# A change to a kernel

A Trainium2 kernel in raw Bass. Each change is traced through the code before it is run; then its result is given, and at the end why.

## The inputs

From the reference program:

~~~python
kernel_name = 'mk_hybrid_d1_jaxref_r8_e1bbb4'
~~~

The reference program's inputs, by name, type and shape:

~~~text
L0_attn_a_x: float32 [4, 512, 128]
L0_attn_a_Wq: float32 [128, 128]
L0_attn_a_bq: float32 [128]
L0_attn_a_Wk: float32 [128, 128]
L0_attn_a_bk: float32 [128]
L0_attn_a_Wv: float32 [128, 128]
L0_attn_a_bv: float32 [128]
L0_attn_a_Wo: float32 [128, 128]
L0_attn_a_bo: float32 [128]
L0_attn_b_Wqkv_w: float32 [3072, 128]
L0_attn_b_Wqkv_b: float32 [3072]
L0_attn_b_Wo_w: float32 [128, 1024]
L0_attn_b_Wo_b: float32 [128]
L0_attn_b_ghost: float32 [16]
L0_ffn_W_r: float32 [128, 128]
L0_ffn_W_k: float32 [128, 128]
L0_ffn_W_v: float32 [128, 128]
L0_ffn_mu_r: float32 [128]
L0_ffn_mu_k: float32 [128]
~~~

## The kernel

This version passes the check below. Parts that the changes do not touch are left out, as marked.

~~~python
from contextlib import ExitStack
import concourse.bass as bass
from concourse import mybir
F32 = mybir.dt.float32
F32R = mybir.dt.float32r
BF16 = mybir.dt.bfloat16
ALU = mybir.AluOpType
ACT = mybir.ActivationFunctionType
AX_X = mybir.AxisListType.X
P = 128
B = 4
S = 512
TILES = S // P
EPS = 1e-5
FLOAT_MAX = 3.0e38
HEADS = 16
HD_A = P // HEADS
GROUP = 4
GROUPS = HEADS // GROUP
BLK = GROUP * HD_A
SCALE_A = HD_A ** -0.5
STEPS = B * GROUPS
SEGS = 8
# ... lines 24 to 26 left out
MAX_AT = 3 * HD_A
HD_B = 64
PAIRS = HEADS // 2
# ... lines 30 to 37 stand in the diff
    + [(2, b) for b in range(1, B)] + [(3, b) for b in range(B)]
LN_AT = {key: n for n, key in enumerate(LN_ORDER)}
class Chip:
    def __init__(self, nc, ctx):
        self.nc, self.ctx = nc, ctx
    def sb(self, name, shape, dt=F32):
        return self.ctx.enter_context(self.nc.sbuf_tensor(name, shape, dt))
    def sems(self, *names):
        return [self.ctx.enter_context(self.nc.semaphore(n)) for n in names]
def memory(c):
    c.ps = c.ctx.enter_context(c.nc.psum_tensor("ps", [P, 8, 512], F32))
    c.x_res = c.sb("x_res", [P, B * TILES, P])
    c.ident = c.sb("ident", [P, P])
# ... lines 51 to 55 left out
    c.zero = c.sb("zero", [P, 1])
# ... lines 57 to 86 left out
    c.v_a = c.sb("v_a", [P, 2, TILES, HEADS, BLK])
    c.q_stack = c.sb("q_stack", [P, 5, S], F32R)
    c.stack = c.sb("stack", [P, 8, S], F32R)
    c.pre = c.sb("pre", [P, 2, S])
    c.neg_max = c.sb("neg_max", [P, 2, GROUP, TILES])
    c.max_cols = c.sb("max_cols", [P, TILES, GROUP, BLK], F32R)
    c.probs = c.sb("probs", [P, 8, TILES * S])
    c.o_sb = c.sb("o_sb", [P, S])
    c.inv_a = c.sb("inv_a", [P, TILES, GROUP])
    c.a_tok = c.sb("a_tok", [P, TILES, P])
    c.a_chan = c.sb("a_chan", [P, S])
    c.xt = c.sb("xt", [P, S + 1])
    c.v_b = c.sb("v_b", [P, TILES, HEADS * HD_B])
# ... lines 100 to 106 stand in the diff
    c.ka_loaded, c.qa_loaded, c.va_loaded, c.x_loaded, c.boa_loaded, c.woa_loaded = c.sems(
        "ka_loaded", "qa_loaded", "va_loaded", "x_loaded", "boa_loaded", "woa_loaded")
    c.wb_loaded, c.later_loaded, c.out_stored = c.sems("wb_loaded", "later_loaded", "out_stored")
    c.ident_high, = c.sems("ident_high")
    c.w_hi, c.w_lo, c.set_const, c.wb_scaled, c.wb_high, c.wb_low = c.sems(
        "w_hi", "w_lo", "set_const", "wb_scaled", "wb_high", "wb_low")
    c.ln_stats, c.ln_mean, c.ln_eps, c.ln_rstd, c.ln_xn, c.ln_turned = c.sems(
        "ln_stats", "ln_mean", "ln_eps", "ln_rstd", "ln_xn", "ln_turned")
    c.xn_hi_ok, c.xn_lo_ok, c.x_bias = c.sems(
        "xn_hi_ok", "xn_lo_ok", "x_bias")
    c.n_ps, c.n_free, c.t_ps, c.t_free, c.oa_ps, c.oa_sb, c.oa_inv = c.sems(
        "n_ps", "n_free", "t_ps", "t_free", "oa_ps", "oa_sb", "oa_inv")
    c.ka_low, c.ka_ok, c.qa_low, c.qa_ok, c.m_hi, c.m_lo = c.sems(
# ... lines 120 to 129 stand in the diff
        "xt_ok", "dx_ok", "xr_ok", "xk_ok", "r_ps", "k_ps")
    c.r_tanh, c.k_relu, c.kact_ok, c.v_ps, c.gated_ok, c.f_added = c.sems(
        "r_tanh", "k_relu", "kact_ok", "v_ps", "gated_ok", "f_added")
# ... lines 133 to 137 left out
def first_loads_sync(c, sp, d):
    raw_ka, raw_qa, raw_va = raw_weights(c)
    sp.dma_start(c.x_res[:, 0:TILES, :], d["x"][0].rearrange("(t p) d -> p t d", p=P)).then_inc(c.x0_loaded, 16)
    sp.dma_start(raw_ka, d["wka"]).then_inc(c.ka_loaded, 16)
    sp.dma_start(raw_qa, d["wqa"]).then_inc(c.qa_loaded, 16)
    sp.dma_start(raw_va, d["wva"]).then_inc(c.va_loaded, 16)
    sp.dma_start(c.bva[:], d["bva"].partition_broadcast(P)).then_inc(c.bva_loaded, 16)
    sp.dma_start(c.boa[:], d["boa"].partition_broadcast(P)).then_inc(c.boa_loaded, 16)
    sp.dma_start(c.woa[:], d["woa"]).then_inc(c.woa_loaded, 16)
# ... lines 147 to 149 left out
def first_loads_scalar(c, act, d):
    act.dma_start(c.ident[:], d["ident"]).then_inc(c.ident_loaded, 16)
    for dst, src in ((c.bka[:], d["bka"]), (c.low_mask[:], d["low_mask"]), (c.bqa[:], d["bqa"])):
        act.dma_start(dst, src).then_inc(c.bias_loaded, 16)
def set_constants(c, pool):
    pool.memset(c.minus_half[:], -0.5).then_inc(c.set_const, 1)
    pool.memset(c.eps[:], EPS).then_inc(c.set_const, 1)
    pool.memset(c.zero[:], 0.0).then_inc(c.set_const, 1)
    pool.memset(c.xt[:, 0:1], 0.0).then_inc(c.set_const, 1)
    pool.memset(c.max_cols[:].bitcast(F32), 0.0).then_inc(c.set_const, 1)
    pool.memset(c.v_a[:], 0.0).then_inc(c.set_const, 1)
    pool.wait_ge(c.set_const, 6)
    pool.memset(c.v_a[:, :, :, :, HD_A:HD_A + 1], 1.0).then_inc(c.set_const, 1)
# ... lines 163 to 166 left out
def later_loads(c, sp, d):
    n = 0
    for dst, src in ((c.v_b[:].rearrange("p t n -> p (t n)")[:, 0:3 * HEADS * HD_B], d["wb"]),
                     (c.causal_mask[:, S - P:S], d["causal"]), (c.bqkb[:], d["bqkb"])):
        sp.dma_start(dst, src).then_inc(c.wb_loaded, 16)
    for dst, src in ((c.wr[:], d["wr"]), (c.wk[:], d["wk"]), (c.wv[:], d["wv"]), (c.mu[:], d["mu"]),
# ... lines 173 to 175 left out
        sp.dma_start(dst, src).then_inc(c.later_loaded, 16)
        n += 16
    sp.wait_ge(c.later_loaded, n)
def scale_later_weights(c, pool):
# ... lines 180 to 183 left out
    pool.tensor_scalar(raw[:, 0:n_q], raw[:, 0:n_q], SCALE_B, None, ALU.mult).then_inc(c.wb_scaled, 1)
    pool.tensor_scalar(c.bqkb[:, 0, :], c.bqkb[:, 0, :], SCALE_B, None, ALU.mult).then_inc(c.wb_scaled, 1)
    pool.memset(c.causal_mask[:, 0:S - P], 0.0).then_inc(c.wb_scaled, 1)
# ... lines 187 to 207 left out
def ln_normalise(c, dve, l, b):
# ... lines 209 to 211 left out
    for t in range(TILES):
        dve.tensor_scalar(c.xn[:, t, :], c.x_res[:, bass.ds(b * TILES + t, 1), :]
                          .rearrange("p a d -> p (a d)"), c.mean_var[:, t, 0:1], c.rstd[:, t:t + 1],
                          ALU.subtract, ALU.mult).then_inc(c.ln_xn, 1)
def ln_pool(c, pool, l, b):
    k = LN_AT[(l, b)]
    pool.wait_ge(c.ln_mean, nth(k, TILES, TILES))
    pool.tensor_tensor(c.var_eps[:], c.mean_var[:, :, 1], c.eps[:], ALU.add).then_inc(c.ln_eps, 1)
# ... lines 220 to 222 left out
def ln_tensor(c, pe, l, b, bank):
    k = LN_AT[(l, b)]
    for t in range(TILES):
        pe.wait_ge(c.ln_xn, nth(k, TILES, t + 1))
        mm = pe.transpose(c.ps[:, bank, t * P:(t + 1) * P], c.xn[:, t, :], c.ident[:])
# ... lines 228 to 238 left out
class Mixing:
    def __init__(self, c, f, b):
        self.c, self.b, self.l, self.k = c, b, 2 * f + 1, f * B + b
        self.f, self.ln = f, LN_AT[(2 * f + 1, b)]
        if self.k < 2:
            flat, first = c.probs[:].rearrange("p s n -> p (s n)"), 10 * CAUSAL
        else:
            flat, first = c.v_a[:].rearrange("p b t h d -> p (b t h d)"), 0
# ... lines 247 to 256 left out
    def receptance(self, pe, bank, shared=False):
# ... lines 258 to 262 left out
        for t in range(TILES):
            tok = slice(t * P, (t + 1) * P)
            mm = pe.matmul(c.ps[:, bank, tok], self.xr[:, tok], c.wr[:], start=True, stop=True)
        mm.then_inc(c.r_ps, 1)
    def values(self, pe, bank, shared=False):
# ... lines 268 to 271 left out
        for t in range(TILES):
            tok = slice(t * P, (t + 1) * P)
            mm = pe.matmul(c.ps[:, bank, tok], self.k_act[:, tok], c.wv[:], start=True, stop=True)
# ... lines 275 to 281 left out
    def normalise(self, engine):
        ln_normalise(self.c, engine, self.l, self.b)
    def reciprocal(self, pool):
        ln_pool(self.c, pool, self.l, self.b)
# ... lines 286 to 317 left out
    def gate(self, dve, bank):
# ... lines 319 to 322 left out
        dve.scalar_tensor_tensor(out=self.gated, in0=self.tanh_r, scalar=1.0, in1=c.ps[:, bank, :],
                                 op0=ALU.add, op1=ALU.mult).then_inc(c.gated_ok, 1)
    def add(self, dve):
        c, k = self.c, self.k
        dve.wait_ge(c.gated_ok, k + 1)
        x_b = c.x_res[:, self.b * TILES:(self.b + 1) * TILES, :]
        dve.scalar_tensor_tensor(out=x_b, in0=self.gated.rearrange("p (t d) -> p t d", t=TILES),
                                 scalar=0.5, in1=x_b, op0=ALU.mult, op1=ALU.add).then_inc(c.f_added, 1)
    def keep_input(self, act, bank):
# ... lines 332 to 334 left out
        act.activation(c.xt[:, 1:S + 1], c.ps[:, bank, :], ACT.Copy).then_inc(c.xt_ok, 1)
    def receive(self, act, bank):
        c, k = self.c, self.k
        act.wait_ge(c.r_ps, k + 1)
        act.wait_ge(c.gated_ok, k)
        act.activation(self.tanh_r, c.ps[:, bank, :], ACT.Tanh, scale=0.5).then_inc(c.r_tanh, 1)
    def store(self, sp, out):
        sp.wait_ge(self.c.f_added, self.k + 1)
# ... lines 343 to 383 left out
def attention(c, d, out):
    nc, ps = c.nc, c.ps
    LAST = STEPS - 1
    ALL = B * PAIRS
    UNITS_OF_PAIR = 2 * TILES
    flat = c.probs[:].rearrange("p s n -> p (s n)")
# ... lines 390 to 402 left out
    def probs(j, kt):
        return c.probs[:, j, kt * S:(kt + 1) * S]
    def scores_of(s, i):
        return 2 * (i % 2), i // 2
    def turned_of(s, i):
        n = SEGS * s + i - T_FIRST
        if not 0 <= n < T_SEGS:
            return None
        at = n % SEGS
# ... lines 412 to 435 stand in the diff
        b, p = divmod(n, PAIRS)
        return 2 * TILES * b + 2 * sum(1 for v in VALUE_STEPS if v < p)
    def values_for(n):
        b, p = divmod(n, PAIRS)
        return 2 * TILES * b + (TILES if p < PAIRS // 2 else 2 * TILES)
    def value_tile(v):
        return v % TILES, v % (2 * TILES) // TILES
    def wait(engine, sem, count):
        if count > 0:
            engine.wait_ge(sem, count)
    with nc.Block() as block:
        @block.tensor
        def _(pe):
# ... lines 449 to 473 left out
            def project_values(b):
                out = n_slot("V", b)
                for t in range(TILES):
                    tok = slice(t * P, (t + 1) * P)
                    mm = three_passes(pe, out[:, tok], (c.xn_hi[:, tok], c.xn_lo[:, tok]), (c.wva_hi[:], c.wva_lo[:]))
                mm.then_inc(c.n_ps, 1)
# ... lines 480 to 482 left out
            def segment(s, i):
                turned = turned_of(s, i)
                for a in range(2):
                    if s < STEPS:
                        j, qt = scores_of(s, i)
# ... lines 488 to 493 left out
                    if turned is not None:
                        n, g, j, kt = turned
# ... lines 496 to 500 left out
            def turn_maxima(g):
# ... lines 502 to 504 left out
                for qt in range(TILES):
                    mm = pe.matmul(out[:, qt * P:(qt + 1) * P],
                                   c.max_cols[:, qt, :, :].rearrange("p j r -> p (j r)"), c.ident_r[:],
                                   start=False, stop=qt == TILES - 1)
                mm.then_inc(c.t_ps, 1)
            def times_values(g, kt):
# ... lines 511 to 515 left out
                pe.wait_ge(c.t_free, t_done("T", SEGS * g + 2 * kt + 1, 1))
                for j in range(GROUP):
                    mm = pe.matmul(ps[BLK * j:BLK * (j + 1), 7, :],
                                   c.v_a[:, b % 2, kt, GROUP * (g % GROUPS) + j, :], probs(j, kt),
                                   start=(kt == 0), stop=(kt == TILES - 1))
                mm.then_inc(c.oa_ps, 1)
            def turn_output(g):
                pe.wait_ge(c.oa_sb, g + 1)
                out = n_slot("O", g)
                for qt in range(TILES):
                    mm = pe.transpose(out[:, qt * P:(qt + 1) * P], c.o_sb[:, qt * P:(qt + 1) * P], c.ident[:])
                mm.then_inc(c.n_ps, 1)
            def turn_batch(b):
                pe.wait_ge(c.n_free, n_done("O", GROUPS * b + GROUPS - 1))
                out = ps[:, t_bank(("A", b)), :] if b == B - 1 else t_slot("A", b)
                for t in range(TILES):
                    mm = pe.transpose(out[:, t * P:(t + 1) * P], c.a_tok[:, t, :], c.ident[:])
                mm.then_inc(c.t_ps, 1)
            def output_product(b):
                pe.wait_ge(c.t_free, t_done("A", b))
                out = n_slot("W", b)
                for t in range(TILES):
                    mm = pe.matmul(out[:, t * P:(t + 1) * P], c.a_chan[:, t * P:(t + 1) * P], c.woa[:],
                                   start=True, stop=True)
                mm.then_inc(c.n_ps, 1)
            def step(s):
# ... lines 542 to 577 left out
            def project_b(n, which, bank, done):
                col = which * HEADS * HD_B + (n % PAIRS) * P
                three_passes(pe, ps[:, bank, :], (c.wb_hi[:, col:col + P], c.wb_lo[:, col:col + P]),
                             (c.xn_hi[:], c.xn_lo[:])).then_inc(done, 1)
            def scores(n, i):
                w = (i + 1) * P
                q = slice(i * P, (i + 1) * P)
                if i == 0:
                    pe.wait_ge(c.qb_lo, n + 1)
                    pe.wait_ge(c.kb_lo, n + 1)
                wait(pe, c.s_exp, UNITS_OF_PAIR * n + 2 * i - 2)
                for q_part, k_part in ((0, 2), (1, 2), (0, 3)):
                    for a in range(2):
                        rows = slice(HD_B * a, HD_B * (a + 1))
                        mm = pe.matmul(ps[:, 2 * (i % 2) + a, 0:w], part(n, q_part)[rows, q],
# ... lines 593 to 657 stand in the diff
                turn_output(s - 3)
                segment(s, 1)
# ... lines 660 to 692 left out
                pe.wait_ge(c.qb_lo, 1)
# ... lines 694 to 697 left out
                pe.wait_ge(c.gated_ok, 2)
                pe.wait_ge(c.r_tanh, 2)
            def step_b(n):
                b, p = divmod(n, PAIRS)
                following = p + 1 < PAIRS
                ahead = p + 1 == PAIRS and b + 1 < B
# ... lines 704 to 712 left out
                if n == 7:
                    pe.wait_ge(c.gated_ok, B)
                if following:
                    project_b(n + 1, 0, 7, c.qb_ps)
                if ahead:
                    ln_tensor(c, pe, 2, b + 1, 7)
                if n == 1:
                    pe.wait_ge(c.n_free, n_done("W", B - 1))
# ... lines 721 to 750 stand in the diff
                scores(n, 3)
                if n == 0:
# ... lines 753 to 763 stand in the diff
                    mix[3].turn_input(pe, 7)
                if n == 4:
# ... lines 766 to 770 left out
                if p in VALUE_STEPS:
                    for v in (0, 1):
                        project_values_b(n, values_before(n) + v)
                if p == OUT_STEP and b > 0:
# ... lines 775 to 788 left out
            for s in range(STEPS):
                step(s)
# ... lines 791 to 830 stand in the diff
            mix[7].receptance(pe, 0)
            mix[7].values(pe, 1)
        @block.vector
        def _(dve):
            def maxima(s, i):
                j, qt = scores_of(s, i)
                if i == 0 and s >= 2:
                    dve.wait_ge(c.m_lo, s - 1)
                for a in range(2):
                    dve.wait_ge(c.n_ps, n_done("N", s, i, a))
                    dve.tensor_reduce(c.neg_max[:, s % 2, j + a, qt:qt + 1], ps[:, n_bank(("N", s, i, a)), :], AX_X,
                                      ALU.max, negate=True).then_inc(c.n_free, 1)
            def divide(g):
                at = BLK * (g % GROUPS)
                o = ps[:, n_bank(("O", g)), :].rearrange("p (t j d) -> p t j d", t=TILES, j=GROUP)
                dve.wait_ge(c.n_ps, n_done("O", g))
                dve.reciprocal(c.inv_a[:], o[:, :, :, HD_A]).then_inc(c.oa_inv, 1)
# ... lines 848 to 850 left out
                dve.tensor_tensor(c.a_tok[:, :, at:at + BLK].rearrange("p t (j d) -> p t j d", j=GROUP),
                                  o[:, :, :, 0:HD_A],
                                  c.inv_a[:].rearrange("p t (j a) -> p t j a", a=1)
                                  .broadcast_to([P, TILES, GROUP, HD_A]), ALU.mult).then_inc(c.n_free, 1)
            def keep_values(b):
# ... lines 856 to 858 left out
                dve.tensor_tensor(c.v_a[:, b % 2, :, :, 0:HD_A],
                                  ps[:, n_bank(("V", b)), :].rearrange("p (t h d) -> p t h d", t=TILES, h=HEADS),
                                  c.bva[:].rearrange("p (a h d) -> p a h d", a=1, h=HEADS)
                                  .broadcast_to([P, TILES, HEADS, HD_A]), ALU.add).then_inc(c.n_free, 1)
# ... lines 863 to 872 left out
            def stack_first_q():
                dve.wait_ge(c.t_free, t_done("Q", 0))
                dve.tensor_scalar(q_low(0), c.pre[:, 1, :], c.low_mask[:, 1:2], None, ALU.mult).then_inc(c.qa_low, 1)
# ... lines 876 to 878 left out
            def step(s):
# ... lines 880 to 896 left out
            def low(n, which, hi_ready, done, bank=7):
                dve.wait_ge(hi_ready, n + 1)
                dve.scalar_tensor_tensor(out=part(n, 2 * which + 1), in0=ps[:, bank, :],
                                         scalar=c.bqkb[:, which, n % PAIRS:n % PAIRS + 1],
                                         in1=part(n, 2 * which).bitcast(F32),
                                         op0=ALU.add, op1=ALU.subtract).then_inc(done, 1)
            def maxima_b(n, i):
                w = (i + 1) * P
                dve.wait_ge(c.s_ps, TILES * n + i + 1)
                if i == 0:
                    wait(dve, c.s_exp, UNITS_OF_PAIR * (n - PAIRS + 1))
                for a in range(2):
                    h = (2 * n + a) % HEADS
                    s = ps[:, 2 * (i % 2) + a, 0:w]
# ... lines 911 to 921 stand in the diff
                dve.tensor_tensor(c.den_b[:], c.sum_b[:, heads, :],
# ... lines 923 to 930 stand in the diff
                dve.wait_ge(c.vb_ps, v + 1)
                wait(dve, c.ob_ps, PAIRS * b if half else PAIRS * b - PAIRS // 2)
                dve.tensor_tensor(c.v_b[:, kt, half * S:(half + 1) * S], ps[:, 4 + v % 2, :],
                                  c.bvb[:, half * S:(half + 1) * S], ALU.add).then_inc(c.vb_ok, 1)
            def add_output_b(b, t):
# ... lines 936 to 938 left out
                dve.tensor_tensor(x_t, ps[:, 4 + t % 2, 0:P], x_t, ALU.add).then_inc(c.b_added, 1)
            def input_low_b(b, bank=7):
                dve.wait_ge(c.xn_hi_ok, B + b + 1)
                dve.tensor_tensor(c.xn_lo[:], ps[:, bank, :], c.xn_hi[:].bitcast(F32), ALU.subtract)\
                   .then_inc(c.xn_lo_ok, 1)
            def last_steps():
# ... lines 945 to 959 left out
                input_low_b(0, 2)
                low(0, 0, c.qb_hi, c.qb_lo, 2)
                mix[1].gate(dve, 1)
                mix[1].add(dve)
                low(0, 1, c.kb_hi, c.kb_lo, 2)
                mix[2].statistics(dve)
            def step_b(n):
                b, p = divmod(n, PAIRS)
                following = p + 1 < PAIRS
                ahead = p + 1 == PAIRS and b + 1 < B
# ... lines 970 to 983 stand in the diff
                    mix[2].mixed(dve)
# ... lines 985 to 992 stand in the diff
                if p + 2 == PAIRS and b + 1 < B:
                    dve.wait_ge(c.f_added, b + 2)
                    ln_statistics(c, dve, 2, b + 1)
                maxima_b(n, 2)
                if following:
# ... lines 998 to 1010 stand in the diff
                    for v in (0, 1):
                        keep_values_b(values_before(n) + v)
# ... lines 1013 to 1016 left out
                if n == 2:
                    mix[3].normalise(dve)
                if n == 6:
                    mix[3].gate(dve, 7)
                    mix[3].add(dve)
# ... lines 1022 to 1026 left out
            dve.tensor_copy(c.ident_r[:], c.ident[:]).then_inc(c.ident_high, 1)
# ... lines 1028 to 1041 left out
            dve.wait_ge(c.set_const, 7)
            for s in range(STEPS):
                step(s)
# ... lines 1045 to 1064 stand in the diff
            mix[4].gate(dve, 1)
            mix[5].mixed(dve)
            mix[4].add(dve)
            add_output_b(B - 1, 0)
            add_output_b(B - 1, 1)
            mix[6].normalise(dve)
# ... lines 1071 to 1073 left out
            mix[5].add(dve)
# ... lines 1075 to 1085 left out
        def _(act):
# ... lines 1087 to 1096 left out
            def set_maxima(g):
                act.wait_ge(c.t_ps, t_done("M", g))
                act.activation(q_turned(g), ps[:, t_bank(("M", g)), :], ACT.Copy).then_inc(c.t_free, 1)
            def exponentials(s, i):
                turned = turned_of(s, i)
                if turned is None:
                    return
                n, g, j, kt = turned
                if g >= 1:
                    act.wait_ge(c.oa_ps, TILES * (g - 1) + kt + 1)
# ... lines 1107 to 1110 left out
            def keep_output(g):
# ... lines 1112 to 1114 left out
                act.activation(c.o_sb[:], ps[:, 7, :], ACT.Copy).then_inc(c.oa_sb, 1)
            def keep_turned(b):
# ... lines 1117 to 1119 left out
                act.activation(c.a_chan[:], ps[:, t_bank(("A", b)), :], ACT.Copy).then_inc(c.t_free, 1)
            def input_high(b):
# ... lines 1122 to 1125 left out
                act.activation(c.xn_hi[:], ps[:, t_bank(("LN", b)), :], ACT.Copy).then_inc(c.xn_hi_ok, 1)
            def step(s):
# ... lines 1128 to 1150 left out
            def high(n, which, ps_ready, done, bank=7):
                act.wait_ge(ps_ready, n + 1)
                wait(act, c.s_ps, TILES * (n - 1))
                act.activation(part(n, 2 * which), ps[:, bank, :], ACT.Identity,
                               bias=c.bqkb[:, which, n % PAIRS:n % PAIRS + 1]).then_inc(done, 1)
            def exponentials_b(n, i):
# ... lines 1157 to 1180 stand in the diff
                    act.wait_ge(c.t_ps, t_done("Q", LAST))
                    act.wait_ge(c.n_ps, n_done("V", B - 1))
                else:
                    act.wait_ge(c.vb_ps, 2 * TILES * b)
                    act.wait_ge(c.kb_ps, PAIRS * b)
                act.activation(c.xn_hi[:], ps[:, bank, :], ACT.Copy).then_inc(c.xn_hi_ok, 1)
            def last_steps():
# ... lines 1188 to 1205 left out
                high(0, 0, c.qb_ps, c.qb_hi, 2)
# ... lines 1207 to 1210 left out
                high(0, 1, c.kb_ps, c.kb_hi, 2)
                keep_output(s - 2)
            def step_b(n):
                b, p = divmod(n, PAIRS)
# ... lines 1215 to 1239 stand in the diff
                exponentials_b(n, 3)
                if n == 1:
                    mix[2].rectify_and_square(act, 6)
# ... lines 1243 to 1255 left out
                keep_q(n)
            for s in range(STEPS):
                step(s)
# ... lines 1259 to 1276 stand in the diff
            mix[6].rectify_and_square(act, 1)
            mix[6].receive(act, 0)
            mix[7].keep_input(act, 0)
            mix[7].rectify_and_square(act, 1)
            mix[7].receive(act, 0)
        @block.sync
# ... lines 1283 to 1288 stand in the diff
        @block.gpsimd
        def _(pool):
            def split_maxima(g):
# ... lines 1292 to 1309 left out
            def stack_q(n):
# ... lines 1311 to 1315 left out
                pool.tensor_tensor(q_stack(n), c.pre[:, 1, :], q_low(n).bitcast(F32), ALU.subtract)\
                    .then_inc(c.qa_ok, 1)
            def step(s):
                b, g = divmod(s, GROUPS)
                if s >= 1:
                    split_maxima(s - 1)
                if s == 3:
                    scale_later_weights(c, pool)
                if 4 <= s < 7:
                    split_later_weights(c, pool, s - 4)
                if g == 1 and b + 1 < B:
                    ln_pool(c, pool, 0, b + 1)
# ... lines 1328 to 1334 left out
                if s == LAST - 1:
                    mix[0].reciprocal(pool)
                    mix[0].normalise(pool)
                if s == LAST:
# ... lines 1339 to 1350 stand in the diff
            stack_k(0)
            stack_k(1)
# ... lines 1353 to 1355 left out
            for s in range(STEPS):
                step(s)
# ... lines 1358 to 1361 left out
            mix[1].squared(pool)
            mix[2].reciprocal(pool)
# ... lines 1364 to 1379 stand in the diff
    with ExitStack() as ctx:
        c = Chip(nc, ctx)
# ... lines 1382 to 1384 left out
def kernel(**inputs):
# ... lines 1386 to 1395 left out
    rows = np.arange(P)
# ... lines 1397 to 1422 left out
~~~

## The check

Each version is built for the chip and then run in the instruction-level simulator with its race detector on. The run must end, and the outputs must be finite and agree with the reference within bounds. A version can fail by a data race, a semaphore race, a deadlock, NaN or inf, wrong values, a read of memory that it has not written, or a refusal by the build. The simulator fills memory that was never written with NaN and refuses most reads of bytes that still belong to an earlier tile. The race detector takes semaphore waits and drains, with what follows from them, as order. Queue order serves between TensorE's matmuls and transposes, except in the row-tile case below; on another engine it does not order a compute instruction's write after an earlier compute instruction's read, whatever the distance. It also counts as data races, when nothing orders them, two engines on one PSUM bank and 32-partition quadrant, reads included; two matmuls from different row tiles of one tiling mode into one bank and quadrant; and two Pool instructions in which different Q7 cores both read or both write the same 16 partitions, the cores being counted from each operand's start partition. A wait on an engine's compute instruction covers its earlier compute instructions. Most reads of SBUF or PSUM bytes last written under another tensor's name are refused, padding included.

## Change 1, to the kernel above

~~~diff
--- before.py
+++ after.py
@@ -30,8 +30,11 @@
 SCALE_B = HD_B ** -0.5
 CAUSAL = TILES * (TILES + 1) // 2 * P
 ROW_AT = [P * i * (i + 1) // 2 for i in range(TILES + 1)]
-COL_AT = [sum((TILES - k) * P for k in range(n)) for n in range(TILES + 1)]
-UNITS = [(0,), (1,), (2, 3)]
+SQ = 32
+QUADS = P // SQ
+SLOTS = 13
+RUN = 2 * SLOTS * SQ
+BLOCKS_IN = 16 * QUADS * QUADS
 def nth(b, per, n):
     return max(b * per + n, 0)
 LN_ORDER = [(0, b) for b in range(B)] + [(1, 0), (1, 1), (2, 0), (1, 2), (1, 3)] \
@@ -100,7 +103,8 @@
     c.neg_max_b = c.sb("neg_max_b", [P, HEADS, TILES])
     c.sum_b = c.sb("sum_b", [P, HEADS, TILES])
     c.den_b = c.sb("den_b", [P, 2, TILES])
-    c.inv_b = c.sb("inv_b", [P, 2, TILES])
+    c.inv_b = c.sb("inv_b", [P, 4, 2, TILES])
+    c.out_more = c.sb("out_more", [P, 3, S])
 def semaphores(c):
     c.x0_loaded, c.ident_loaded, c.bias_loaded, c.bva_loaded = c.sems(
         "x0_loaded", "ident_loaded", "bias_loaded", "bva_loaded")
@@ -120,10 +124,12 @@
         "ka_low", "ka_ok", "qa_low", "qa_ok", "m_hi", "m_lo")
     c.vb_ps, c.vb_ok, c.qb_ps, c.qb_hi, c.qb_lo, c.kb_ps = c.sems(
         "vb_ps", "vb_ok", "qb_ps", "qb_hi", "qb_lo", "kb_ps")
-    c.kb_hi, c.kb_lo, c.s_ps, c.s_max, c.s_exp, c.xp_ps = c.sems(
-        "kb_hi", "kb_lo", "s_ps", "s_max", "s_exp", "xp_ps")
-    c.xp_act, c.xp_dve, c.den_ok, c.inv_ok, c.p_normal = c.sems(
-        "xp_act", "xp_dve", "den_ok", "inv_ok", "p_normal")
+    c.kb_hi, c.kb_lo, c.s_ps, c.s_max, c.s_exp = c.sems(
+        "kb_hi", "kb_lo", "s_ps", "s_max", "s_exp")
+    c.den_ok, c.inv_ok, c.r_turned, c.r_sb, c.o_normal = c.sems(
+        "den_ok", "inv_ok", "r_turned", "r_sb", "o_normal")
+    c.wide_ok, = c.sems("wide_ok")
+    c.squares_ok, c.even_in, c.odd_in = c.sems("squares_ok", "even_in", "odd_in")
     c.ob_ps, c.ob_sb, c.wob_ps, c.b_added = c.sems(
         "ob_ps", "ob_sb", "wob_ps", "b_added")
     c.xt_ok, c.dx_ok, c.xr_ok, c.xk_ok, c.r_ps, c.k_ps = c.sems(
@@ -412,24 +418,22 @@
         return n, n // SEGS, 2 * (at % 2), at // 2
     def part(n, which):
         return c.stack[:, 4 * ((n + 1) % 2) + which, :]
-    def p_at(n, a):
-        at = (2 * (n % 3) + a) * CAUSAL
-        return flat[:, at:at + CAUSAL]
-    def p_rows(n, i):
-        at = 2 * (n % 3) * CAUSAL
-        return flat[:, at:at + 2 * CAUSAL].rearrange("p (a n) -> p a n", a=2)[:, :, ROW_AT[i]:ROW_AT[i + 1]]
-    def pt_at(n, a):
-        at = (6 + 2 * (n % 2) + a) * CAUSAL
-        return flat[:, at:at + CAUSAL]
+    def p_rows(i):
+        return flat[:, 0:2 * CAUSAL].rearrange("p (a n) -> p a n", a=2)[:, :, ROW_AT[i]:ROW_AT[i + 1]]
+    def squares(n):
+        at = 2 * CAUSAL + (n % 2) * QUADS * RUN
+        return flat[:, at:at + QUADS * RUN].rearrange("p (g r) -> p g r", g=QUADS)
+    def turned(n):
+        at = 2 * CAUSAL + (2 + n % 2) * QUADS * RUN
+        return flat[:, at:at + QUADS * RUN].rearrange("p (g r) -> p g r", g=QUADS)
+    def blocks_in(n):
+        return c.odd_in if n % 2 else c.even_in
     def out_at(p):
-        if p == PAIRS - 1:
-            return c.pre[:, 0, :]
-        at = 10 * CAUSAL + p * S
-        return flat[:, at:at + S]
-    def unit_columns(u):
-        return COL_AT[UNITS[u][0]], sum(TILES - k for k in UNITS[u]) * P
-    def unit_bank(a, u):
-        return 4 + (3 * a + u) % 2
+        at = 2 * CAUSAL + 4 * QUADS * RUN
+        v_flat = c.v_a[:].rearrange("p b t h d -> p (b t h d)")
+        return (flat[:, at:at + S], c.out_more[:, 0, :], c.out_more[:, 1, :], c.out_more[:, 2, :],
+                c.o_sb[:], c.a_chan[:], v_flat[:, 7 * S:8 * S], c.pre[:, 0, :])[p]
+    inv_chan = c.pre[:, 1, :]
     VALUE_STEPS = (0, 1, 2, 4)
     OUT_STEP = 3
     def values_before(n):
@@ -593,65 +597,53 @@
                                        part(n, k_part)[rows, 0:w],
                                        start=(q_part, k_part) == (0, 2), stop=(q_part, k_part) == (0, 3))
                 mm.then_inc(c.s_ps, 1)
-            def turn_b(n, a, u):
-                if u == 0:
-                    pe.wait_ge(c.p_normal, TILES * (n + 1))
-                if a == 0 and u < 2:
-                    step_before = n + 1
-                    b, p = divmod(step_before, PAIRS)
-                    wait(pe, c.xp_dve, 4 * (n - 1) + 3 + u)
-                    if p in VALUE_STEPS and step_before < ALL:
-                        pe.wait_ge(c.vb_ok, values_before(step_before) + u + 1)
-                    if p == OUT_STEP and b > 0 and step_before < ALL:
-                        pe.wait_ge(c.b_added, TILES * (b - 1) + 3 + u)
-                elif (a, u) in ((0, 2), (1, 2)):
-                    pe.wait_ge(c.xp_act, 2 * n + a + 1)
-                else:
-                    pe.wait_ge(c.xp_dve, 4 * n + 1 + u)
-                col = 0
-                for kt in UNITS[u]:
-                    for qt in range(kt, TILES):
-                        at = ROW_AT[qt] + kt * P
-                        mm = pe.transpose(ps[:, unit_bank(a, u), col:col + P], p_at(n, a)[:, at:at + P], c.ident[:])
-                        col += P
-                mm.then_inc(c.xp_ps, 1)
-            def times_values_b(n, kt):
-                if kt == 0:
-                    pe.wait_ge(c.vb_ok, values_for(n))
-                    pe.wait_ge(c.gated_ok, 3)
-                    wait(pe, c.ob_sb, n)
-                    pe.wait_ge(c.xp_act, 2 * n + 2)
-                    pe.wait_ge(c.xp_dve, 4 * n + 4)
-                w = (TILES - kt) * P
-                for a in range(2):
-                    h = (2 * n + a) % HEADS
-                    mm = pe.matmul(ps[HD_B * a:HD_B * (a + 1), 6, kt * P:S], c.v_b[:, kt, h * HD_B:(h + 1) * HD_B],
-                                   pt_at(n, a)[:, COL_AT[kt]:COL_AT[kt] + w],
-                                   start=(kt == 0), stop=(kt == TILES - 1))
-                if kt == TILES - 1:
-                    mm.then_inc(c.ob_ps, 1)
+            def turn_reciprocals(n):
+                step_before = n + 3
+                b, p = divmod(step_before, PAIRS)
+                pe.wait_ge(c.wide_ok, n + 1)
+                wait(pe, c.r_sb, n)
+                if p in VALUE_STEPS + (VALUE_STEPS[-1] + 1,) and step_before < ALL:
+                    pe.wait_ge(c.vb_ok, values_before(step_before))
+                if p == OUT_STEP + 1 and b > 0 and step_before < ALL:
+                    pe.wait_ge(c.b_added, TILES * b)
+                for t in range(TILES):
+                    mm = pe.transpose(ps[:, 4, t * P:(t + 1) * P], c.a_tok[:, t, :], c.ident[:])
+                mm.then_inc(c.r_turned, 1)
+            def times_values_b(n):
+                pe.wait_ge(c.vb_ok, values_for(n))
+                pe.wait_ge(c.gated_ok, 3)
+                wait(pe, c.ob_sb, n)
+                pe.wait_ge(blocks_in(n), BLOCKS_IN * (n // 2 + 1))
+                for kt in range(TILES):
+                    for a in range(2):
+                        h = (2 * n + a) % HEADS
+                        first = (a * SLOTS + 4 * kt) * SQ
+                        rows = slice(HD_B * a, HD_B * (a + 1))
+                        out = ps[rows, 6, :].rearrange("p (g n) -> p g n", g=QUADS)[:, :, kt * SQ:P]
+                        mm = pe.matmul(out, c.v_b[:, kt, h * HD_B:(h + 1) * HD_B],
+                                       turned(n)[:, :, first:first + P - kt * SQ],
+                                       start=(kt == 0), stop=(kt == TILES - 1))
+                mm.then_inc(c.ob_ps, 1)
             def project_values_b(n, v):
                 t, half = value_tile(v)
                 tok = slice(t * P, (t + 1) * P)
                 col = 2 * HEADS * HD_B + half * S
-                wait(pe, c.xp_dve, 4 * (n - 2) + 3 + v % 2)
+                wait(pe, c.r_sb, n - 2)
                 wait(pe, c.vb_ok, v - 1)
                 three_passes(pe, ps[:, 4 + v % 2, :], (c.xn_hi[:, tok], c.xn_lo[:, tok]),
                              (c.wb_hi[:, col:col + S], c.wb_lo[:, col:col + S])).then_inc(c.vb_ps, 1)
-            def output_product_b(b, t, turned):
+            def output_product_b(b, t, pairs_done):
                 if t == 0:
-                    pe.wait_ge(c.ob_sb, PAIRS * (b + 1))
+                    pe.wait_ge(c.o_normal, PAIRS * (b + 1))
                 if t < 2:
-                    pe.wait_ge(c.xp_dve, 4 * turned + 3 + t)
+                    pe.wait_ge(c.r_sb, pairs_done)
+                    pe.wait_ge(c.vb_ok, values_for(PAIRS * (b + 1) + 3) if b + 1 < B else 2 * TILES * B)
                 else:
                     pe.wait_ge(c.b_added, TILES * b + t - 1)
                 for p in range(PAIRS):
                     mm = pe.matmul(ps[:, 4 + t % 2, 0:P], out_at(p)[:, t * P:(t + 1) * P],
                                    c.wob[:, p, :], start=(p == 0), stop=(p == PAIRS - 1))
                 mm.then_inc(c.wob_ps, 1)
-            def all_values(n):
-                for kt in range(TILES):
-                    times_values_b(n, kt)
             def last_steps():
                 s = STEPS
                 segment(s, 0)
@@ -721,30 +713,22 @@
                     mix[2].turn_input(pe, 6)
                 if n == 2:
                     mix[2].values(pe, 6, shared=True)
-                if n >= 2:
-                    turn_b(n - 2, 0, 0)
-                    turn_b(n - 2, 0, 1)
+                if n >= 3:
+                    times_values_b(n - 3)
                 scores(n, 1)
                 if n == 0:
                     turn_batch(B - 1)
-                if n >= 3:
-                    times_values_b(n - 3, 0)
-                if n >= 2:
-                    turn_b(n - 2, 0, 2)
                 if following:
                     pe.wait_ge(c.qb_lo, n + 2)
                     project_b(n + 1, 1, 7, c.kb_ps)
                 if ahead:
                     pe.wait_ge(c.xn_lo_ok, B + b + 2)
                     project_b(n + 1, 0, 7, c.qb_ps)
+                if n >= 3:
+                    turn_reciprocals(n - 3)
                 scores(n, 2)
                 if n == 1:
                     mix[2].keys(pe, 6)
-                if n >= 2:
-                    turn_b(n - 2, 1, 0)
-                    turn_b(n - 2, 1, 1)
-                if n >= 3:
-                    times_values_b(n - 3, 1)
                 if ahead:
                     pe.wait_ge(c.qb_lo, n + 2)
                     project_b(n + 1, 1, 7, c.kb_ps)
@@ -753,11 +737,6 @@
                     output_product(B - 1)
                 if n == 1:
                     mix[2].receptance(pe, 6, shared=True)
-                if n >= 2:
-                    turn_b(n - 2, 1, 2)
-                if n >= 3:
-                    times_values_b(n - 3, 2)
-                    times_values_b(n - 3, 3)
                 if 3 <= n < 7:
                     pe.wait_ge(c.kb_lo, n + 2)
                 if n == 3:
@@ -791,40 +770,28 @@
             last_steps()
             for n in range(ALL):
                 step_b(n)
-            turn_b(ALL - 2, 0, 0)
-            turn_b(ALL - 2, 0, 1)
-            times_values_b(ALL - 3, 0)
-            times_values_b(ALL - 3, 1)
-            turn_b(ALL - 2, 0, 2)
-            turn_b(ALL - 2, 1, 0)
-            turn_b(ALL - 2, 1, 1)
-            times_values_b(ALL - 3, 2)
-            times_values_b(ALL - 3, 3)
-            turn_b(ALL - 2, 1, 2)
+            times_values_b(ALL - 3)
+            turn_reciprocals(ALL - 3)
             pe.wait_ge(c.s_exp, UNITS_OF_PAIR * ALL)
             mix[4].turn_input(pe, 0)
-            turn_b(ALL - 1, 0, 0)
-            turn_b(ALL - 1, 0, 1)
-            all_values(ALL - 2)
-            turn_b(ALL - 1, 0, 2)
+            times_values_b(ALL - 2)
+            turn_reciprocals(ALL - 2)
             mix[4].keys(pe, 1)
             mix[4].receptance(pe, 0)
-            turn_b(ALL - 1, 1, 0)
-            turn_b(ALL - 1, 1, 1)
-            turn_b(ALL - 1, 1, 2)
             mix[5].turn_input(pe, 0)
             mix[4].values(pe, 1)
-            all_values(ALL - 1)
+            times_values_b(ALL - 1)
+            turn_reciprocals(ALL - 1)
             mix[5].keys(pe, 1)
             mix[5].receptance(pe, 0)
-            output_product_b(B - 1, 0, ALL - 1)
-            output_product_b(B - 1, 1, ALL - 1)
+            output_product_b(B - 1, 0, ALL)
+            output_product_b(B - 1, 1, ALL)
             mix[6].turn_input(pe, 0)
             mix[5].values(pe, 1)
-            output_product_b(B - 1, 2, ALL - 1)
+            output_product_b(B - 1, 2, ALL)
             mix[6].keys(pe, 1)
             mix[6].receptance(pe, 0)
-            output_product_b(B - 1, 3, ALL - 1)
+            output_product_b(B - 1, 3, ALL)
             mix[7].turn_input(pe, 0)
             mix[6].values(pe, 1)
             mix[7].keys(pe, 1)
@@ -911,11 +878,14 @@
                     dve.tensor_tensor_reduce(out=s, in0=s, in1=c.causal_mask[:, S - w:S], scale=-1.0,
                                              scalar=FLOAT_MAX, op0=ALU.add, op1=ALU.min,
                                              accum_out=c.neg_max_b[:, h, i:i + 1]).then_inc(c.s_max, 1)
-            def copy_turned(n, a, u):
-                col, w = unit_columns(u)
-                dve.wait_ge(c.xp_ps, 6 * n + 3 * a + u + 1)
-                wait(dve, c.ob_ps, n - 1)
-                dve.tensor_copy(pt_at(n, a)[:, col:col + w], ps[:, unit_bank(a, u), 0:w]).then_inc(c.xp_dve, 1)
+            def turn_squares(n, i):
+                dve.wait_ge(c.s_exp, UNITS_OF_PAIR * n + 2 * i + 2)
+                if i == 0:
+                    wait(dve, blocks_in(n), BLOCKS_IN * (n // 2))
+                for a in range(2):
+                    to = squares(n).rearrange("p g (a s q) -> p a s g q", a=2, s=SLOTS)[:, a, bass.ds(i, i + 1, step=3), :, :]
+                    dve.transpose(to, p_rows(i)[:, a, :].rearrange("p (k g q) -> p k g q", g=QUADS, q=SQ))\
+                       .then_inc(c.squares_ok, 1)
             def reciprocals(n):
                 heads = slice((2 * n) % HEADS, (2 * n) % HEADS + 2)
                 dve.wait_ge(c.s_exp, UNITS_OF_PAIR * (n + 1))
@@ -923,8 +893,8 @@
                                   c.ghost[:, heads].rearrange("p (a b) -> p a b", b=1)
                                   .broadcast_to([P, 2, TILES]), ALU.add).then_inc(c.den_ok, 1)
                 dve.wait_ge(c.den_ok, n + 1)
-                wait(dve, c.p_normal, TILES * n)
-                dve.reciprocal(c.inv_b[:], c.den_b[:]).then_inc(c.inv_ok, 1)
+                wait(dve, c.wide_ok, n - 3)
+                dve.reciprocal(c.inv_b[:, n % 4, :, :], c.den_b[:]).then_inc(c.inv_ok, 1)
             def keep_values_b(v):
                 kt, half = value_tile(v)
                 b = v // (2 * TILES)
@@ -970,14 +940,13 @@
                 maxima_b(n, 0)
                 if n == 0:
                     divide(LAST)
+                if following:
+                    low(n + 1, 0, c.qb_hi, c.qb_lo)
+                if ahead:
+                    input_low_b(b + 1)
                 if n >= 1:
                     reciprocals(n - 1)
-                if following:
-                    low(n + 1, 0, c.qb_hi, c.qb_lo)
-                if n >= 2:
-                    copy_turned(n - 2, 0, 1)
-                if ahead:
-                    input_low_b(b + 1)
+                    turn_squares(n - 1, 3)
                 maxima_b(n, 1)
                 if n == 1:
                     mix[2].difference(dve)
@@ -985,8 +954,7 @@
                 if n == 2:
                     mix[2].gate(dve, 6)
                     mix[2].add(dve)
-                if n >= 2:
-                    copy_turned(n - 2, 0, 2)
+                turn_squares(n, 0)
                 if n == 4:
                     mix[3].difference(dve)
                     mix[3].mixed(dve)
@@ -998,13 +966,11 @@
                     low(n + 1, 1, c.kb_hi, c.kb_lo)
                 if ahead:
                     low(n + 1, 0, c.qb_hi, c.qb_lo)
-                if n >= 2:
-                    copy_turned(n - 2, 1, 1)
+                turn_squares(n, 1)
                 if ahead:
                     low(n + 1, 1, c.kb_hi, c.kb_lo)
                 maxima_b(n, 3)
-                if n >= 2:
-                    copy_turned(n - 2, 1, 2)
+                turn_squares(n, 2)
                 if p + 2 == PAIRS and b + 1 < B:
                     ln_normalise(c, dve, 2, b + 1)
                 if p in VALUE_STEPS:
@@ -1045,20 +1011,13 @@
             last_steps()
             for n in range(ALL):
                 step_b(n)
+            turn_squares(ALL - 1, 3)
+            reciprocals(ALL - 1)
             mix[4].statistics(dve)
-            reciprocals(ALL - 1)
-            copy_turned(ALL - 2, 0, 1)
-            copy_turned(ALL - 2, 0, 2)
-            copy_turned(ALL - 2, 1, 1)
-            copy_turned(ALL - 2, 1, 2)
             mix[4].normalise(dve)
             mix[5].statistics(dve)
             mix[4].difference(dve)
             mix[4].mixed(dve)
-            copy_turned(ALL - 1, 0, 1)
-            copy_turned(ALL - 1, 0, 2)
-            copy_turned(ALL - 1, 1, 1)
-            copy_turned(ALL - 1, 1, 2)
             mix[5].normalise(dve)
             mix[6].statistics(dve)
             mix[5].difference(dve)
@@ -1157,24 +1116,26 @@
                 w = (i + 1) * P
                 if n == 0 and i == 0:
                     act.wait_ge(c.oa_ps, TILES * STEPS)
+                wait(act, c.squares_ok, UNITS_OF_PAIR * (n - 1) + 2 * (i + 1))
                 if i == 0:
-                    wait(act, c.xp_ps, 6 * (n - 2))
                     wait(act, c.den_ok, n - PAIRS + 1)
                 for a in range(2):
                     h = (2 * n + a) % HEADS
                     act.wait_ge(c.s_max, UNITS_OF_PAIR * n + 2 * i + a + 1)
-                    act.activation(p_at(n, a)[:, ROW_AT[i]:ROW_AT[i] + w], ps[:, 2 * (i % 2) + a, 0:w], ACT.Exp,
+                    act.activation(p_rows(i)[:, a, :], ps[:, 2 * (i % 2) + a, 0:w], ACT.Exp,
                                    scale=-1.0, bias=c.neg_max_b[:, h, i:i + 1], accum_out=c.sum_b[:, h, i:i + 1])\
                        .then_inc(c.s_exp, 1)
-            def copy_turned(n, a):
-                act.wait_ge(c.xp_ps, 6 * n + 3 * a + 1)
-                wait(act, c.ob_ps, n - 1)
-                act.activation(pt_at(n, a)[:, 0:S], ps[:, unit_bank(a, 0), :], ACT.Copy).then_inc(c.xp_act, 1)
+            def keep_reciprocals(n):
+                act.wait_ge(c.r_turned, n + 1)
+                wait(act, c.o_normal, n)
+                act.activation(inv_chan, ps[:, 4, :], ACT.Copy).then_inc(c.r_sb, 1)
             def keep_output_b(n):
                 act.wait_ge(c.ob_ps, n + 1)
                 if n % PAIRS == 0:
                     wait(act, c.wob_ps, TILES * (n // PAIRS))
-                act.activation(out_at(n % PAIRS), ps[:, 6, :], ACT.Copy).then_inc(c.ob_sb, 1)
+                act.activation(out_at(n % PAIRS).rearrange("p (t g q) -> p t g q", t=TILES, g=QUADS),
+                               ps[:, 6, :].rearrange("p (g t q) -> p t g q", g=QUADS, t=TILES), ACT.Copy)\
+                   .then_inc(c.ob_sb, 1)
             def input_high_b(b, bank=7):
                 act.wait_ge(c.ln_turned, LN_AT[(2, b)] + 1)
                 if b == 0:
@@ -1215,25 +1176,23 @@
                 following = p + 1 < PAIRS
                 ahead = p + 1 == PAIRS and b + 1 < B
                 exponentials_b(n, 0)
-                if n >= 4:
-                    keep_output_b(n - 4)
                 if following:
                     high(n + 1, 0, c.qb_ps, c.qb_hi)
                 if ahead:
                     input_high_b(b + 1)
                 if n == 1:
                     mix[2].keep_input(act, 6)
-                if n >= 2:
-                    copy_turned(n - 2, 0)
                 exponentials_b(n, 1)
                 if n == 0:
                     keep_turned(B - 1)
+                if n >= 3:
+                    keep_output_b(n - 3)
                 if following:
                     high(n + 1, 1, c.kb_ps, c.kb_hi)
                 if ahead:
                     high(n + 1, 0, c.qb_ps, c.qb_hi)
-                if n >= 2:
-                    copy_turned(n - 2, 1)
+                if n >= 3:
+                    keep_reciprocals(n - 3)
                 exponentials_b(n, 2)
                 if ahead:
                     high(n + 1, 1, c.kb_ps, c.kb_hi)
@@ -1259,18 +1218,16 @@
             last_steps()
             for n in range(ALL):
                 step_b(n)
-            keep_output_b(ALL - 4)
-            copy_turned(ALL - 2, 0)
-            copy_turned(ALL - 2, 1)
             keep_output_b(ALL - 3)
+            keep_reciprocals(ALL - 3)
             mix[4].keep_input(act, 0)
-            copy_turned(ALL - 1, 0)
             keep_output_b(ALL - 2)
+            keep_reciprocals(ALL - 2)
             mix[4].rectify_and_square(act, 1)
             mix[4].receive(act, 0)
-            copy_turned(ALL - 1, 1)
             mix[5].keep_input(act, 0)
             keep_output_b(ALL - 1)
+            keep_reciprocals(ALL - 1)
             mix[5].rectify_and_square(act, 1)
             mix[5].receive(act, 0)
             mix[6].keep_input(act, 0)
@@ -1283,6 +1240,13 @@
         def _(sp):
             first_loads_sync(c, sp, d)
             later_loads(c, sp, d)
+            for n in range(ALL):
+                sp.wait_ge(c.squares_ok, UNITS_OF_PAIR * (n + 1))
+                wait(sp, c.ob_ps, n - 1)
+                for g in range(QUADS):
+                    for h in range(QUADS):
+                        sp.dma_start(turned(n)[SQ * h:SQ * (h + 1), g, :], squares(n)[SQ * g:SQ * (g + 1), h, :])\
+                          .then_inc(blocks_in(n), 16)
             for b in range(B):
                 mix[B + b].store(sp, out)
             sp.wait_ge(c.out_stored, B * 16)
@@ -1339,12 +1303,18 @@
                     mix[0].difference(pool)
                     mix[1].reciprocal(pool)
                     mix[1].normalise(pool)
-            def normalise(n):
+            def widen_reciprocals(n):
                 pool.wait_ge(c.inv_ok, n + 1)
-                for i in range(TILES):
-                    w = (i + 1) * P
-                    pool.tensor_tensor(p_rows(n, i), p_rows(n, i), c.inv_b[:, :, i:i + 1].broadcast_to([P, 2, w]),
-                                       ALU.mult).then_inc(c.p_normal, 1)
+                wait(pool, c.r_turned, n)
+                pool.tensor_tensor(c.a_tok[:].rearrange("p t (a d) -> p t a d", a=2),
+                                   c.inv_b[:, n % 4, :, :].rearrange("p a (t d) -> p t a d", d=1)
+                                   .broadcast_to([P, TILES, 2, HD_B]),
+                                   c.zero[:].rearrange("p (a b d) -> p a b d", a=1, b=1)
+                                   .broadcast_to([P, TILES, 2, HD_B]), ALU.add).then_inc(c.wide_ok, 1)
+            def divide_output(n):
+                pool.wait_ge(c.ob_sb, n + 1)
+                pool.wait_ge(c.r_sb, n + 1)
+                pool.tensor_tensor(out_at(n % PAIRS), out_at(n % PAIRS), inv_chan, ALU.mult).then_inc(c.o_normal, 1)
             set_constants(c, pool)
             ln_pool(c, pool, 0, 0)
             pool.wait_ge(c.bias_loaded, 3 * 16)
@@ -1364,16 +1334,25 @@
             mix[2].normalise(pool)
             for n in range(1, ALL):
                 b, p = divmod(n, PAIRS)
-                normalise(n - 1)
+                if n >= 4:
+                    divide_output(n - 4)
+                if n >= 3:
+                    widen_reciprocals(n - 3)
                 if n == 1:
                     mix[3].reciprocal(pool)
                 if p + 2 == PAIRS and b + 1 < B:
                     ln_pool(c, pool, 2, b + 1)
                 if p + 1 == PAIRS and b + 1 < B:
                     add_bias(c, pool, 2, b + 1, c.bob)
+            divide_output(ALL - 4)
+            widen_reciprocals(ALL - 3)
             mix[4].reciprocal(pool)
-            normalise(ALL - 1)
+            divide_output(ALL - 3)
+            widen_reciprocals(ALL - 2)
+            divide_output(ALL - 2)
+            widen_reciprocals(ALL - 1)
             mix[5].reciprocal(pool)
+            divide_output(ALL - 1)
             mix[6].reciprocal(pool)
             mix[7].reciprocal(pool)
 def build(nc, d, out):
~~~

### Trace

1. The hunks, in order:
   - Constants: `COL_AT` and `UNITS` go. `SQ`=32, `QUADS`=4, `SLOTS`=13, `RUN`=832 and `BLOCKS_IN`=256 arrive.
   - SBUF: `inv_b` gets four slots, and `out_more` is new (6 KiB per partition).
   - Semaphores: `xp_*` and `p_normal` go. `r_turned`, `r_sb`, `o_normal`, `wide_ok`, `squares_ok`, `even_in` and `odd_in` arrive.
   - Address helpers: one probability buffer, two `squares`, two `turned`, a new `out_at`, and `inv_chan` = `pre[:,1]`.
   - PE: `turn_b` becomes `turn_reciprocals` (bank 4). `times_values_b` (bank 6) is one call. The waits of `project_values_b` and `output_product_b` change, and so do step order and tail.
   - DVE: `turn_squares` replaces `copy_turned`; `reciprocals` waits on `wide_ok`.
   - ScalarE: `exponentials_b` waits on `squares_ok`. `keep_reciprocals` is new. `keep_output_b` moves from n-4 to n-3.
   - SP: 16 block DMAs per pair. Pool: `widen_reciprocals` and `divide_output` replace `normalise`.

2. Addresses. CAUSAL = 1280, so the rows end at 2560. `squares` takes 2560 to 9216, `turned` takes 9216 to 15872, and `out_at(0)` takes 15872 to 16384. The flat size is 8*2048 = 16384, an exact fit. Does `turned(1)` (from 12544) hit the buffers of mix 0 and 1, which start at 12800? Its DMA waits for `squares_ok` 16, a DVE increment made after `mix[1].add(dve)`, so it comes later. `v_a` is 4096 wide and `out_at(6)` is its last 512; the extent of the mixing buffers there is left out.

3. Slot algebra. `bass.ds(i, i + 1, step=3)` gives slots i+3k. For i=3 they are 3, 6, 9, 12, within 13. The reader takes slots 4kt to 4kt+3-kt, and (kt,qt) sits at 4kt+(qt-kt) = 3kt+qt, so they agree. Slots 7, 10 and 11 are moved by DMA but no matmul reads them.

4. Layout. The Trainium skill's VectorE page says DVE transposes independent 32x32 blocks. A block of query quadrant G and key quadrant g lands in partitions 32G.., column group g. The DMA `turned(n)[SQ * h..., g, :]` from `squares(n)[SQ * g..., h, :]` puts the key quadrant on partitions and the query quadrant in the columns. The product is in (g t q) order, and `keep_output_b` rewrites it as (t g q). The values are right.

5. Probability reuse. `exponentials_b(n,i)` waits for `squares_ok` 8(n-1)+2(i+1), exactly the transposes of (n-1,i). For n=1, i=3 that is 8, reached by `turn_squares(0, 3)` in DVE step 1 after `maxima_b(1,0)`. No cycle here.

6. DMA counts. For n=2, `turn_squares(2,0)` waits for `even_in` 256 = 16 DMAs * 16. DMA 2 is issued only after `squares_ok` 24, so increments of DMA 0 and 2 never mix. `turned` reuse waits for `ob_ps` n-1, which is product n-2. This closes.

7. Reciprocals. `inv_b` slot n%4 waits for `wide_ok` n-3, so the widen of n-4 has read it. First write of `a_tok` by Pool: `inv_ok` 1 follows `s_exp` 8, hence `scores(0,3)`, hence `turn_batch(B - 1)` earlier on PE. `inv_chan` is overwritten only after `o_normal` n. These close.

8. Bank 4 at p=3. `turn_reciprocals` there has no `vb_ok` wait, since 3 is not in the tuple. Can it overwrite value tile v=8b+4 from step p=2 before DVE has read it? PE has just waited for `qb_lo` n+2, raised by DVE's `low(n+1,0)` in step n, after the `keep_values_b` of step n-1. It closes.

9. The moved `keep_output_b`. ScalarE step n now runs exponentials 0 and 1, then `keep_output_b(n - 3)`, then `keep_reciprocals(n - 3)`, then exponentials 2. For n=3 the pair is 0 and the count TILES*0 is skipped. For steps 4 to 10 the pairs 1 to 7 are not multiples of 8. At n=11 the pair is 8, so `wait(act, c.wob_ps, TILES * (n // PAIRS))` asks for `wob_ps` >= 4.

10. Who raises `wob_ps`? Only `output_product_b`, four times per batch. In the steps PE calls it under `if p == OUT_STEP and b > 0:`, after `scores(n, 3)`. Step 11 is b=1, p=3, so batch 0's products run in PE step 11. Previously pair 8 was kept in ScalarE step 12, after them. Can PE complete all four while ScalarE stands before `keep_reciprocals(8)` and `exponentials_b(11, 2)`?

11. t=0 first. It waits for `o_normal` 8: Pool's `divide_output(7)` in iteration 11 needs `ob_sb` 8 and `r_sb` 8, both from ScalarE step 10, so this is met. Next comes `pe.wait_ge(c.r_sb, pairs_done)`. The call's argument is in left-out lines. Bank 4 holds the reciprocals of pair 8, turned in this same PE step, so safety needs `r_sb` 9. That increment is behind the blocked ScalarE wait. A smaller argument would let t=0 overwrite bank 4 unread.

12. t=2 and t=3, independent of that argument. They wait for `b_added` 1 and 2. DVE step 11 runs `maxima_b(11,3)` and then `turn_squares(n, 2)`, which waits for `s_exp` 88+4+2 = 94. That is `exponentials_b(11, 2)`, behind ScalarE's wait. The DVE call of `add_output_b` for this step is not printed, but the value block with which it shares the step's end comes after `turn_squares(n, 2)`. That gives a second cycle.

13. Is there an escape? Before ScalarE's wait, `s_exp` reaches 92, enough for `scores(11,3)` (88+6-2 = 92). PE therefore does reach the products and stops there. ScalarE holds for `wob_ps` 4, PE for `r_sb` 9 or `b_added`, and DVE for `s_exp` 94. Engines take their waits in program order, so none moves.

14. Remaining places. In the tail, `keep_output_b(ALL-3..ALL-1)` are pairs 29 to 31, with no `wob_ps` wait. Pool's `divide_output(n-4)` before `widen_reciprocals(n-3)` forms no cycle. The SBUF total cannot be formed from the printed lines.

15. Weighing. Layout, counts and buffer reuse hold up through step 10. The move of `keep_output_b` from n-4 to n-3 puts pair 8's wait for batch 0's output products ahead of the ScalarE work those products need. The circular wait at step 11 is met on every schedule, and the forecast is a deadlock. The residual doubt is the hidden calls and the unseen space total.

Verdict before the run: it deadlocks (chance of passing: 6 in 100).

### Result

The version read memory that it had not written, or went out of bounds.

~~~text
RuntimeError: Attempt to read data for sbuf tensor probs (id: 50) accessed memory that's partially uninitialized
~~~

## Trying a fix

The message names a read in `probs` of partly unwritten bytes. `turn_squares` fills slots i+3k, i.e. 0-6, 8, 9 and 12; the DMA copies all 13 slots of `squares(n)[..., h, :]`, so it also reads 7, 10 and 11. `times_values` uses only `probs(j, kt)` with j < 4, columns below 8192, while `squares(1)` ends at 9216. Its h=2, a=1 run starts at 7968, which puts slot 7 at 8192; likely nothing wrote there. `SLOTS` with the whole-run copy set it off.

A repair must write the holes before the first copy. DVE can do so once, after `s_exp` 2, without changing a count. The wait cycle of steps 9-13 is a second, hidden fault: only the output copy at `OUT_STEP` must move behind the products.

~~~diff
--- before.py
+++ after.py
@@ -883,4 +883,9 @@
                 if i == 0:
                     wait(dve, blocks_in(n), BLOCKS_IN * (n // 2))
+                if n == 0 and i == 0:
+                    holes = flat[:, 2 * CAUSAL:2 * CAUSAL + 2 * QUADS * RUN].rearrange(
+                        "p (m s q) -> p m s q", s=SLOTS, q=SQ)
+                    dve.memset(holes[:, :, 7:8, :], 0.0)
+                    dve.memset(holes[:, :, 10:12, :], 0.0)
                 for a in range(2):
                     to = squares(n).rearrange("p g (a s q) -> p a s g q", a=2, s=SLOTS)[:, a, bass.ds(i, i + 1, step=3), :, :]
@@ -1177,4 +1182,6 @@
                 ahead = p + 1 == PAIRS and b + 1 < B
                 exponentials_b(n, 0)
+                if p == OUT_STEP + 1 and b > 0:
+                    keep_output_b(n - 4)
                 if following:
                     high(n + 1, 0, c.qb_ps, c.qb_hi)
@@ -1186,5 +1193,5 @@
                 if n == 0:
                     keep_turned(B - 1)
-                if n >= 3:
+                if n >= 3 and (p != OUT_STEP or b == 0):
                     keep_output_b(n - 3)
                 if following:
~~~

The two memsets cover slots 7, 10 and 11 of all 16 runs; SP's wait on `squares_ok` 8 covers them, and `s_exp` 2 follows `oa_ps` 64. Pair 8 is now kept in step 12, after step 11's products, while `keep_reciprocals(8)` stays in step 11 and supplies `r_sb` 9. Counts and space stay equal. Left-out calls, mixing extents and races that the first stop hid remain the risk; a pass is somewhat more likely than not. Chance of passing: 66 in 100.

The patched version passed the check.

The memsets are the only lines of the patch that write further bytes of `probs`, so the pass bears out the gaps as what the message reports; it was not run on a chip. The memsets only quiet the check, since no product uses those bytes. "A repair must write the holes" is false: the copy could skip them. The `OUT_STEP` edit was not tested alone and rests on left-out calls to `output_product_b`. It gives up the early output copy of pairs 8, 16 and 24; a second buffer could replace "must move".

## Why change 1 failed

The check refuses a read of unwritten memory, and a DMA's copy is such a read, whatever is later done with the bytes. Before the change, `copy_turned` moved exactly the `w` columns that the transposes of its unit had written, so no gap was copied.

`times_values_b` reads slots 0-3, 4-6, 8-9 and 12, so the copied gap bytes never enter a product. By the code, a chip would copy stale bytes and ignore them, so for this fault only the checker objects.

The trace in hindsight. Step 3 stopped short. It found, truly, that "Slots 7, 10 and 11 are moved by DMA but no matmul reads them" and closed there, as if only a matmul's read counted. Step 2 had the span of `squares`; comparing its end with the columns that `probs(j, kt)` uses for four heads would have shown the gap. Step 15's "Layout, counts and buffer reuse hold up through step 10" passes over that read, so its forecast of a deadlock missed the fault that stopped the run.

The deadlock of steps 9 to 13 was not run: the failure likely comes in pair 1's copies, long before step 11, and the patched version changes both places at once. With the left-out calls placed as the trace places them, the waits form a cycle, so it is likely a real second fault.

Steps 12 and 13 put DVE's stop too late, though. Before `turn_squares(n, 2)` and its `s_exp` 94, DVE step 11 runs `low(n + 1, 1, c.kb_hi, c.kb_lo)`, which needs `kb_hi` 13. ScalarE raises that in `high(n + 1, 1, c.kb_ps, c.kb_hi)`, also behind its wait for `wob_ps` 4. The cycle through `b_added` therefore already closes at `kb_hi` 13.

The patched version takes that wait out of step 11: pair 8 is kept in step 12, after `exponentials_b(n, 0)`, as it was before the change.

To carry over. When a change packs blocks into strided slots and an instruction then copies the whole run, list the slots written and treat the copy as a read of the gaps. For the check, every gap column of each buffer copy must either have been last written under the same tensor's name or be skipped by the copy, even if no later instruction uses it.
